# A change to a kernel

A Trainium2 kernel in Tile for eight cores. Each change is traced through the code before it is run; then its result is given, and at the end why.

## The reference

~~~python
import numpy as np
import jax
import jax.numpy as jnp
def _softmax(x, axis=-1):
    return jax.nn.softmax(x, axis=axis)
def _gelu(x):
    return jax.nn.gelu(x, approximate=True)
def _silu(x):
    return jax.nn.silu(x)
def _sigmoid(x):
    return jax.nn.sigmoid(x)
def _layernorm(x, axis=-1, eps=1e-05):
    m = jnp.mean(x, axis=axis, keepdims=True)
    v = jnp.var(x, axis=axis, keepdims=True)
    return (x - m) / jnp.sqrt(v + eps)
def _scatter_add(tgt, idx, src, axis=0):
    return tgt.at[idx].add(src)
def _segment_sum(src, seg, n):
    return jax.ops.segment_sum(src, seg, n)
kernel_name = 'mk_prb_d1_jaxref_r8_0a79ff'
def setup_float32(seed: int=0):
    np.random.seed(seed)
    _w = jnp.asarray
    def _L0_attn_setup():
        import jax, jax.numpy as jnp
        import numpy as np
        D_MODEL = 128
        N_HEADS = 16
        D_HEAD = 64
        LAMBDA_INIT = 0.8
        key = jax.random.key(0)
        ks = jax.random.split(key, 6)
        B, S = (2, 256)
        std = 0.02
        x = jax.random.normal(ks[0], (B, S, D_MODEL), dtype=jnp.float32)
        Wq = jax.random.normal(ks[1], (D_MODEL, 2 * N_HEADS * D_HEAD), dtype=jnp.float32) * std
        Wk = jax.random.normal(ks[2], (D_MODEL, 2 * N_HEADS * D_HEAD), dtype=jnp.float32) * std
        Wv = jax.random.normal(ks[3], (D_MODEL, 2 * N_HEADS * D_HEAD), dtype=jnp.float32) * std
        Wo = jax.random.normal(ks[4], (N_HEADS * D_HEAD, D_MODEL), dtype=jnp.float32) * std
        lq1 = jnp.zeros((D_HEAD,), dtype=jnp.float32)
        lk1 = jnp.zeros((D_HEAD,), dtype=jnp.float32)
        lq2 = jnp.zeros((D_HEAD,), dtype=jnp.float32)
        lk2 = jnp.zeros((D_HEAD,), dtype=jnp.float32)
        return {'x': x, 'Wq': Wq, 'Wk': Wk, 'Wv': Wv, 'Wo': Wo, 'lq1': lq1, 'lk1': lk1, 'lq2': lq2, 'lk2': lk2}
    _L0_attn_in = _L0_attn_setup()
    def _L0_ffn_setup():
        import jax, jax.numpy as jnp
        import numpy as np
        T, Z, D_DIM = (8, 256, 128)
        N_EXP, P_SLOT, H = (64, 32, 128)
        LN_EPS = 1e-05
        key = jax.random.key(0)
        k = jax.random.split(key, 5)
        s = 0.02
        return {'x': jax.random.normal(k[0], (T, Z, D_DIM), dtype=jnp.float32), 'phi_w': jax.random.normal(k[1], (N_EXP * P_SLOT, D_DIM), dtype=jnp.float32) * s, 'phi_b': jax.random.normal(k[2], (N_EXP * P_SLOT,), dtype=jnp.float32) * s, 'expert_w': jax.random.normal(k[3], (N_EXP, D_DIM, H), dtype=jnp.float32) * s, 'expert_b': jax.random.normal(k[4], (N_EXP, H), dtype=jnp.float32) * s}
    _L0_ffn_in = _L0_ffn_setup()
    _d = {'L0_attn_x': _L0_attn_in['x'], 'L0_attn_Wq': _L0_attn_in['Wq'], 'L0_attn_Wk': _L0_attn_in['Wk'], 'L0_attn_Wv': _L0_attn_in['Wv'], 'L0_attn_Wo': _L0_attn_in['Wo'], 'L0_attn_lq1': _L0_attn_in['lq1'], 'L0_attn_lk1': _L0_attn_in['lk1'], 'L0_attn_lq2': _L0_attn_in['lq2'], 'L0_attn_lk2': _L0_attn_in['lk2'], 'L0_ffn_phi_w': _L0_ffn_in['phi_w'], 'L0_ffn_phi_b': _L0_ffn_in['phi_b'], 'L0_ffn_expert_w': _L0_ffn_in['expert_w'], 'L0_ffn_expert_b': _L0_ffn_in['expert_b']}
    _x0 = _d['L0_attn_x']
    _d['L0_attn_x'] = jax.random.normal(jax.random.fold_in(jax.random.key(0), 1), (16, 256, 128), dtype=_x0.dtype)
    del _x0
    return _d
def reference_float32(L0_attn_x, L0_attn_Wq, L0_attn_Wk, L0_attn_Wv, L0_attn_Wo, L0_attn_lq1, L0_attn_lk1, L0_attn_lq2, L0_attn_lk2, L0_ffn_phi_w, L0_ffn_phi_b, L0_ffn_expert_w, L0_ffn_expert_b):
    def _L0_attn_ref(x, Wq, Wk, Wv, Wo, lq1, lk1, lq2, lk2):
        import jax, jax.numpy as jnp
        import numpy as np
        D_MODEL = 128
        N_HEADS = 16
        D_HEAD = 64
        LAMBDA_INIT = 0.8
        B, S, D = x.shape
        h, dh = (N_HEADS, D_HEAD)
        q = (x @ Wq).reshape(B, S, 2, h, dh)
        k = (x @ Wk).reshape(B, S, 2, h, dh)
        v = (x @ Wv).reshape(B, S, 2, h, dh)
        q1, q2 = (q[:, :, 0], q[:, :, 1])
        k1, k2 = (k[:, :, 0], k[:, :, 1])
        v1, v2 = (v[:, :, 0], v[:, :, 1])
        scale = 1.0 / jnp.sqrt(jnp.asarray(dh, dtype=x.dtype))
        lam = jnp.exp(jnp.dot(lq1, lk1)) - jnp.exp(jnp.dot(lq2, lk2)) + LAMBDA_INIT
        causal = jnp.tril(jnp.ones((S, S), dtype=bool))
        neg_inf = jnp.asarray(-1e+30, dtype=x.dtype)
        s1 = jnp.einsum('bshd,bthd->bhst', q1, k1) * scale
        s2 = jnp.einsum('bshd,bthd->bhst', q2, k2) * scale
        s1 = jnp.where(causal, s1, neg_inf)
        s2 = jnp.where(causal, s2, neg_inf)
        a1 = jax.nn.softmax(s1, axis=-1)
        a2 = jax.nn.softmax(s2, axis=-1)
        o = jnp.einsum('bhst,bthd->bshd', a1, v1) - lam * jnp.einsum('bhst,bthd->bshd', a2, v2)
        o = o.reshape(B, S, h * dh) * (1.0 - LAMBDA_INIT)
        return o @ Wo
    def _L0_ffn_ref(x, phi_w, phi_b, expert_w, expert_b):
        import jax, jax.numpy as jnp
        import numpy as np
        T, Z, D_DIM = (8, 256, 128)
        N_EXP, P_SLOT, H = (64, 32, 128)
        LN_EPS = 1e-05
        t, z, d = x.shape
        n = expert_w.shape[0]
        p = phi_w.shape[0] // n
        logits = (jnp.einsum('tzd,ed->tze', x, phi_w) + phi_b).reshape(t, z, n, p)
        D = jax.nn.softmax(logits, axis=3)
        C = jax.nn.softmax(logits, axis=2)
        X_tilde = jnp.einsum('tznp,tzd->npd', D, x)
        X_tilde = jnp.clip(X_tilde, -33000.0, 65000.0)
        mu = jnp.mean(X_tilde, axis=-1, keepdims=True)
        var = jnp.mean(jnp.square(X_tilde - mu), axis=-1, keepdims=True)
        X_tilde = (X_tilde - mu) * jax.lax.rsqrt(var + LN_EPS)
        X_tilde = jnp.tanh(X_tilde)
        Y_tilde = jnp.einsum('npd,ndH->npH', X_tilde, expert_w) + expert_b[:, None, :]
        Y = jnp.einsum('tznp,npH->tzH', C, Y_tilde)
        return Y
    x = L0_attn_x
    xn = _layernorm(x, axis=-1)
    x = x + _L0_attn_ref(xn, L0_attn_Wq, L0_attn_Wk, L0_attn_Wv, L0_attn_Wo, L0_attn_lq1, L0_attn_lk1, L0_attn_lq2, L0_attn_lk2) + _L0_ffn_ref(xn, L0_ffn_phi_w, L0_ffn_phi_b, L0_ffn_expert_w, L0_ffn_expert_b)
    return x
_drawn_inputs = setup_float32
def setup_float32(seed=0):
    import zlib
    import numpy as np
    out = dict(_drawn_inputs(seed))
    spreads = {'L0_attn_lq1': (0.0, 2.0),
     'L0_attn_lk1': (0.0, 2.0),
     'L0_attn_lq2': (0.0, 0.8),
     'L0_attn_lk2': (0.0, 0.8)}
    factors = {'L0_attn_Wq': 8.0,
     'L0_attn_Wk': 8.0,
     'L0_attn_Wv': 8.0,
     'L0_attn_Wo': 8.0,
     'L0_ffn_phi_b': 64.0,
     'L0_ffn_phi_w': 8.0,
     'L0_ffn_expert_w': 8.0,
     'L0_ffn_expert_b': 55.394}
    for name, (base, spread) in spreads.items():
        noise = np.random.default_rng([zlib.crc32(name.encode()), seed]).standard_normal(out[name].shape)
        drawn = base * np.exp(spread * noise) if base else spread * noise
        out[name] = jnp.asarray(drawn.astype(out[name].dtype))
    for name, factor in factors.items():
        out[name] = (out[name] * factor).astype(out[name].dtype)
    return out
def setup_inputs():
    return {k: jnp.asarray(v).astype(jnp.bfloat16) for k, v in setup_float32(0).items()}
def reference(**inputs):
    out = reference_float32(**{k: v.astype(jnp.float32) for k, v in inputs.items()})
    return jax.tree.map(lambda v: v.astype(jnp.bfloat16), out)
~~~

## The kernel

This version passes the check below. Parts that the changes do not touch are left out, as marked.

~~~python
import random
import concourse.bass as bass
import concourse.tile as tile
from concourse import libnrt, mybir
ALL = ("core_a", "core_b", "hbm")
GROUPS = [list(range(8))]
F32 = mybir.dt.float32
BF16 = mybir.dt.bfloat16
ALU = mybir.AluOpType
ACTF = mybir.ActivationFunctionType
E = mybir.EngineType
FFN = 1.0
BOOST = 20.0
BIAS = 0.1
ABIAS = 0.0
PBIAS = 0.3
WARM = 8
STEP = 1.1
SEEDS = (169797, 168491, 412841, 229603, 882490, 58984, 534946, 966328)
SHARE = 0.04
SIGMA = 2.0
LEAD = 6
GRAIN = 0.1
def input_shard_spec():
    return {
        "L0_attn_x": (ALL, None, None),
        "L0_ffn_expert_w": (ALL, None, None),
        "L0_ffn_expert_b": (ALL, None),
    }
def kernel(tc, ins, outs):
    nc = tc.nc
    x_in = ins["L0_attn_x"]
    out = outs[0]
    from contextlib import ExitStack
    with ExitStack() as es:
        cst = es.enter_context(tc.sbuf_pool(name="cst", bufs=1))
        big = es.enter_context(tc.sbuf_pool(name="big", bufs=1))
        pp = es.enter_context(tc.sbuf_pool(name="pp", bufs=10))
        slow = es.enter_context(tc.sbuf_pool(name="slow", bufs=1))
        ps_sc = es.enter_context(tc.psum_pool(name="ps_sc", bufs=2))
        ps_mm = es.enter_context(tc.psum_pool(name="ps_mm", bufs=4))
        def mm_tile(shape, dt, name):
            return ps_mm.tile(shape, dt, name=name, tag="mm")
        x_sb = cst.tile([128, 4, 128], BF16, name="x_sb")
        for b in range(2):
            nc.sync.dma_start(out=x_sb[:, 2 * b:2 * b + 2, :], in_=x_in[b, :, :].rearrange("(i p) d -> p i d", p=128))
        w_sb = {nm: big.tile([128, 2048], BF16, name=nm + "_sb") for nm in ("Wq", "Wk", "Wv")}
        def load_w(nm, half):
            r = slice(1024 * half, 1024 * half + 1024)
            nc.sync.dma_start(out=w_sb[nm][:, r], in_=ins["L0_attn_" + nm][:, r])
        load_w("Wq", 0)
        load_w("Wk", 0)
        lq = cst.tile([128, 4, 64], BF16, name="lq")
        for j, nm in enumerate(("lq1", "lq2", "lk1", "lk2")):
            nc.scalar.dma_start(out=lq[:, j, :], in_=ins["L0_attn_" + nm][:].partition_broadcast(128))
        phib_sb = cst.tile([16, 128], BF16, name="phib_sb")
        nc.scalar.dma_start(out=phib_sb[:], in_=ins["L0_ffn_phi_b"][:].rearrange("(c k) -> c k", k=128))
        load_w("Wq", 1)
        load_w("Wk", 1)
        load_w("Wv", 0)
        load_w("Wv", 1)
        phi_sb = big.tile([128, 16, 128], BF16, name="phi_sb")
        phi_src = ins["L0_ffn_phi_w"][:, :].rearrange("(c k) d -> k c d", k=128)
        nc.sync.dma_start(out=phi_sb[:, 0:8, :], in_=phi_src[:, 0:8, :])
        nc.sync.dma_start(out=phi_sb[:, 8:16, :], in_=phi_src[:, 8:16, :])
        wo_sb = big.tile([128, 8, 128], BF16, name="wo_sb")
        nc.sync.dma_start(out=wo_sb[:], in_=ins["L0_attn_Wo"][:, :].rearrange("(c k) d -> k c d", k=128))
        ew_sb = big.tile([128, 8, 128], BF16, name="ew_sb")
        nc.sync.dma_start(out=ew_sb[:], in_=ins["L0_ffn_expert_w"][:, :, :].rearrange("n d h -> d n h"))
        eb_sb = cst.tile([128, 2, 128], BF16, name="eb_sb")
        xq_sb = cst.tile([128, 4, 128], BF16, name="xq_sb")
        nc.sync.dma_start(out=xq_sb[:].rearrange("p (b a) d -> p b (a d)", b=2), in_=x_in[:, :, :].rearrange("b (p a) d -> p b (a d)", a=2))
        phir = phi_sb[0:1, :, :].rearrange("p c k -> p (c k)")
        for n in range(8):
            nc.sync.dma_start(out=eb_sb[32 * (n % 4):32 * (n % 4) + 32, n // 4, :],
                              in_=ins["L0_ffn_expert_b"][n, :].partition_broadcast(32))
        order = es.enter_context(tc.manual_schedule(engines={E.PE, E.DVE, E.Activation, E.Pool, E.SP}))
        ident = cst.tile([128, 128], BF16, name="ident")
        mhalf = cst.tile([128, 4], F32, name="mhalf")
        v_sb = big.tile([128, 4, 32, 65], BF16, name="v_sb")
        perm = cst.tile([128, 32, 4], BF16, name="perm")
        selc = cst.tile([128, 8, 64], BF16, name="selc")
        zsel = cst.tile([128, 96], BF16, name="zsel")
        onec = cst.tile([128, 128], BF16, name="onec")
        lexp = cst.tile([128, 2], F32, name="lexp")
        nc.vector.memset(ident[:], 0.0)
        nc.vector.memset(perm[:], 0.0)
        nc.vector.memset(onec[:], 1.0)
        nc.vector.memset(selc[:], 1.0)
        nc.scalar.activation(lexp[:], onec[:, 0:2], ACTF.Exp)
        nc.gpsimd.memset(mhalf[:], -0.5)
        nc.gpsimd.affine_select(out=ident[:], in_=ident[:], pattern=[[-1, 128]], compare_op=ALU.not_equal,
                                fill=1.0, base=0, channel_multiplier=1)
        nc.gpsimd.memset(v_sb[:, :, :, 64:65], 1.0)
        warm = mm_tile([128, 512], F32, "warm")
        for _ in range(WARM):
            nc.tensor.matmul(warm[:], lhsT=onec[:], rhs=selc[:].rearrange("k c m -> k (c m)"), start=True, stop=True)
        xn = cst.tile([128, 4, 128], BF16, name="xn")
        st = cst.tile([128, 4, 6], F32, name="st")
        mv = cst.tile([128, 4, 2], F32, name="mv")
        rstd = cst.tile([128, 4], F32, name="rstd")
        xnT = cst.tile([128, 512], BF16, name="xnT")
        def stats(b):
            for i in (2 * b, 2 * b + 1):
                nc.vector.bn_stats(out=st[:, i, :], in_=x_sb[:, i, :])
                nc.vector.bn_aggr(out=mv[:, i, :], in_=st[:, i, :])
            r = rstd[:, 2 * b:2 * b + 2]
            nc.vector.tensor_scalar(out=r, in0=mv[:, 2 * b:2 * b + 2, 1], scalar1=1e-5, scalar2=None, op0=ALU.add)
            nc.gpsimd.tensor_tensor(out=r, in0=r, in1=mhalf[:, 0:2], op=ALU.pow)
        def normed(b):
            xt_ps = mm_tile([128, 256], BF16, "xt_ps")
            for k in range(2):
                i = 2 * b + k
                nc.vector.tensor_scalar(out=xn[:, i, :], in0=x_sb[:, i, :], scalar1=mv[:, i, 0:1],
                                        scalar2=rstd[:, i:i + 1], op0=ALU.subtract, op1=ALU.mult)
                nc.tensor.transpose(xt_ps[:, 128 * k:128 * k + 128], xn[:, i, :], ident[:])
            nc.vector.tensor_copy(out=xnT[:, 256 * b:256 * b + 256], in_=xt_ps[:])
        stats(0)
        stats(1)
        nc.gpsimd.affine_select(out=perm[:], in_=perm[:], pattern=[[-1, 32], [-32, 4]], compare_op=ALU.not_equal,
                                fill=1.0, base=0, channel_multiplier=1)
        def late_constants():
            nc.gpsimd.affine_select(out=selc[:, :, 32:64], in_=selc[:, :, 32:64], pattern=[[128, 8], [-32, 32]],
                                    compare_op=ALU.is_ge, fill=0.0, base=0, channel_multiplier=1)
            nc.gpsimd.affine_select(out=selc[:, :, 32:64], in_=selc[:, :, 32:64], pattern=[[-128, 8], [32, 32]],
                                    compare_op=ALU.is_ge, fill=0.0, base=31, channel_multiplier=-1)
            nc.gpsimd.tensor_copy(out=zsel[:, 0:32], in_=ident[:, 32:64])
            nc.gpsimd.tensor_copy(out=zsel[:, 32:64], in_=ident[:, 96:128])
            nc.gpsimd.tensor_tensor(out=zsel[:, 64:96], in0=ident[:, 0:32], in1=ident[:, 64:96], op=ALU.add)
            nc.gpsimd.memset(gath_all[:].rearrange("p b r f -> p (b r f)").bitcast(F32), 0.0)
        LAMBDA_INIT = 0.8
        OUT_SCALE = 1.0 - LAMBDA_INIT
        lprod = cst.tile([128, 2, 64], F32, name="lprod")
        ldot = cst.tile([128, 2], F32, name="ldot")
        ndiff = cst.tile([128, 1], F32, name="ndiff")
        nlam = cst.tile([128, 1], F32, name="nlam")
        sel32 = cst.tile([128, 32], F32, name="sel32")
        def lambdas():
            nc.vector.tensor_tensor(out=lprod[:], in0=lq[:, 0:2, :], in1=lq[:, 2:4, :], op=ALU.mult)
            nc.vector.tensor_reduce(out=ldot[:], in_=lprod[:], axis=mybir.AxisListType.X, op=ALU.add)
            nc.scalar.activation(lexp[:], ldot[:], ACTF.Exp)
            nc.vector.tensor_tensor(out=ndiff[:], in0=lexp[:, 1:2], in1=lexp[:, 0:1], op=ALU.subtract)
            nc.vector.tensor_scalar(out=nlam[:], in0=ndiff[:], scalar1=-LAMBDA_INIT, scalar2=OUT_SCALE, op0=ALU.add, op1=ALU.mult)
        def selectors():
            nc.vector.tensor_reduce(out=sel32[:], in_=ident[:].rearrange("k (j m) -> k m j", j=4), axis=mybir.AxisListType.X, op=ALU.add)
            nc.vector.tensor_copy(out=selc[:, :, 0:32], in_=sel32[:].unsqueeze(1).broadcast_to([128, 8, 32]))
        ops = []
        POOLS = {"mm": 4, "sc": 2, "p": 10}
        SHAPES = {"sc": ([128, 2, 512], F32), "p": ([128, 2, 3, 128], BF16)}
        WHERE = {"mm": ps_mm, "sc": ps_sc, "p": pp}
        class Buf:
            def __init__(self, tag, name, shape=None, dt=None, kind=None):
                self.tag, self.name, self.kind = tag, name, kind
                self.shape, self.dt = SHAPES.get(tag, (shape, dt))
                self.users, self.end, self.tile = 0, 0.0, None
            def make(self):
                self.tile = WHERE[self.tag].tile(self.shape, self.dt, name=self.name, tag=self.tag)
        class Op:
            def __init__(self, fn, cost, deps=(), alloc=None, free=(), mode="full", lat=0.0, every=False, own=0.0):
                self.fn, self.cost, self.deps, self.alloc, self.free = fn, cost, list(deps), alloc, list(free)
                self.mode, self.lat, self.every, self.own = mode, lat, every, own
                for f in self.free:
                    f.users += 1
                self.end = self.prio = self.eng = None
                ops.append(self)
        class At:
            def __init__(self, t):
                self.end, self.lat = t - 0.19, 0.0
        def copy_to(dst, src, n, scale=None):
            def fn(eng):
                d, s_ = dst, src()
                if eng == "act":
                    if scale is None:
                        nc.scalar.copy(out=d, in_=s_)
                    else:
                        nc.scalar.activation(d, s_, ACTF.Copy, scale=scale)
                elif scale is None:
                    nc.vector.tensor_copy(out=d, in_=s_)
                else:
                    nc.vector.tensor_scalar(out=d, in0=s_, scalar1=scale, scalar2=None, op0=ALU.mult)
            ca = n / 1200 + 0.052 + (0.093 if scale is not None and not isinstance(scale, float) else 0.0)
            return fn, {"act": ca, "dve": n / 960 + 0.065}
        MM = 0.264
        dma = {nm: At(t) for nm, t in (("Wq0", 3.8), ("Wk0", 4.6), ("Wq1", 6.0), ("Wk1", 6.8), ("Wv0", 7.6), ("Wv1", 8.4),
                                       ("phi0", 9.8), ("phi1", 11.3), ("lq", 6.0))}
        xnT_op = {}
        qT = big.tile([128, 16, 512], BF16, name="qT")
        kT = big.tile([128, 16, 512], BF16, name="kT")
        qk_op = {}
        def project(c, parts):
            for b in parts:
                t = slice(256 * b, 256 * b + 256) if len(parts) == 1 else slice(0, 512)
                n = t.stop - t.start
                for w, dst in (("Wq", qT), ("Wk", kT)):
                    ps = Buf("mm", "qk", [128, n], F32)
                    m = Op(lambda e, ps=ps, w=w, t=t: nc.tensor.matmul(ps.tile[:], lhsT=w_sb[w][:, 128 * c:128 * c + 128], rhs=xnT[:, t], start=True, stop=True),
                           {"pe": MM * n / 512}, [dma[w + str(c // 8)]] + [xnT_op[k] for k in parts], alloc=ps)
                    fn, cost = copy_to(dst[:, c, t], lambda ps=ps: ps.tile[:], n)
                    v = Op(fn, cost, [m], free=[ps])
                    for k in parts:
                        qk_op.setdefault((c, k), []).append(v)
                if len(parts) == 2:
                    break
        v_op = {}
        def values(i, q):
            ps = Buf("mm", "vps", [128, 512], F32)
            m = Op(lambda e: nc.tensor.matmul(ps.tile[:], lhsT=xnT[:, 128 * i:128 * i + 128], rhs=w_sb["Wv"][:, 512 * q:512 * q + 512], start=True, stop=True),
                   {"pe": MM}, [dma["Wv" + str(q // 2)], xnT_op[i // 2]], alloc=ps)
            fn, cost = copy_to(v_sb[:, i, 8 * q:8 * q + 8, 0:64], lambda: ps.tile[:].rearrange("t (h d) -> t h d", d=64), 512,
                               scale=OUT_SCALE if q < 2 else nlam[:])
            v_op[i, q] = Op(fn, cost, [m] + ([nlam_op] if q >= 2 else []), free=[ps])
        phiT = big.tile([128, 2048], BF16, name="phiT")
        phib = cst.tile([128, 16], F32, name="phib")
        phi_op = {}
        def phi_t(g):
            pt = Buf("mm", "pt", [128, 1024], BF16)
            def fn(e):
                for c in range(8):
                    nc.tensor.transpose(pt.tile[:, 128 * c:128 * c + 128], phi_sb[:, 8 * g + c, :], ident[:])
            m = Op(fn, {"pe": 0.6}, [dma[f"phi{g}"]], alloc=pt)
            phi_op[g] = Op(lambda e: nc.vector.tensor_copy(out=phiT[:, 1024 * g:1024 * g + 1024], in_=pt.tile[:]), {"dve": 0.6}, [m], free=[pt])
        def phi_bias():
            pb = Buf("mm", "pb_ps", [128, 16], BF16)
            m = Op(lambda e: nc.tensor.transpose(pb.tile[:], phib_sb[:], ident[0:16, 0:16]), {"pe": 0.07}, [dma["lq"]], alloc=pb)
            phi_op["b"] = Op(lambda e: nc.vector.tensor_copy(out=phib[:], in_=pb.tile[:]), {"dve": 0.08}, [m], free=[pb])
        eT = big.tile([128, 16, 512], BF16, name="eT")
        e_op = {}
        def logits(c):
            lg = Buf("mm", "lg", [128, 512], F32, "act")
            m = Op(lambda e: nc.tensor.matmul(lg.tile[:], lhsT=phiT[:, 128 * c:128 * c + 128], rhs=xnT[:], start=True, stop=True),
                   {"pe": MM}, [phi_op[c // 8], xnT_op[0], xnT_op[1]], alloc=lg)
            e_op[c] = Op(lambda e: nc.scalar.activation(eT[:, c, :], lg.tile[:], ACTF.Exp, bias=phib[:, c:c + 1]), {"act": 0.575},
                         [m, phi_op["b"]], free=[lg])
        rc = cst.tile([128, 512], BF16, name="rc")
        rall = cst.tile([128, 4, 96], BF16, name="rall")
        rrep = cst.tile([128, 4, 4, 32], BF16, name="rrep")
        ssb = cst.tile([128, 512], BF16, name="ssb")
# ... lines 238 to 240 left out
            def part(lo, hi):
                def fn(e):
                    for c in range(lo, hi):
                        r = slice(64 * (c % 2), 64 * (c % 2) + 64)
                        nc.tensor.matmul(sums.tile[r, :], lhsT=selc[:, c // 2, :], rhs=eT[:, c, :], start=(c < 2), stop=(c >= 14),
                                         skip_group_check=True)
                return fn
# ... lines 248 to 252 left out
            def fz(e):
                for k in range(4):
                    nc.tensor.matmul(zs.tile[:, k, :], lhsT=ssb[:, 128 * k:128 * k + 128], rhs=zsel[:], start=True, stop=True)
            n_op["zs"] = zo = Op(fz, {"pe": 0.22}, [ev, const_op], alloc=zs)
            def recip(i):
                def fn(e):
                    with nc.allow_low_precision(reason="softmax normaliser in bf16"):
                        nc.vector.reciprocal(out=rall[:, i, :], in_=zs.tile[:, i, :])
                return fn
# ... lines 262 to 266 left out
            def fr(e):
                for i in range(4):
                    nc.tensor.matmul(rp.tile[:, 128 * i:128 * i + 128], lhsT=rrep[:, i, :, :].rearrange("z a p -> z (a p)"), rhs=ident[:], start=True, stop=True)
# ... lines 270 to 272 left out
        dz = big.tile([128, 4, 16, 128], BF16, name="dz")
# ... lines 274 to 276 left out
            def fn(e):
                for c in range(8):
                    nc.tensor.transpose(tp.tile[:, c, :], eT[:, 8 * h + c, 128 * i:128 * i + 128], perm[:].rearrange("k a m -> k (a m)"))
            m = Op(fn, {"pe": 0.55}, [e_op[c] for c in range(8 * h, 8 * h + 8)] + [const_op, n_op[i - 1] if i else n_op["zs"]], alloc=tp)
            def scale(e):
                for q in range(2):
                    nc.vector.tensor_tensor(
                        out=dz[:, i, 8 * h + q:8 * h + 8:2, :].rearrange("z c (p n) -> z c p n", n=4),
                        in0=tp.tile[:, q:8:2, :].rearrange("z c (p n) -> z c p n", n=4),
                        in1=rall[:, i, 32 * q + 16 * h:32 * q + 16 * h + 16].rearrange("z (c n) -> z c n", n=4).unsqueeze(2).broadcast_to([128, 4, 32, 4]),
                        op=ALU.mult)
            d_op.append(Op(scale, {"dve": 0.68}, [m, n_op[i]], free=[tp]))
        xp = big.tile([128, 8, 256], BF16, name="xp")
        xr = big.tile([128, 8, 256], BF16, name="xr")
        x_op = []
        def xtilde(g):
            xps = Buf("mm", "xps", [128, 4, 128], F32)
            def fn(e):
                for c in range(4):
                    for i in range(4):
                        nc.tensor.matmul(xps.tile[:, c, :], lhsT=dz[:, i, 4 * g + c, :], rhs=xn[:, i, :], start=(i == 0), stop=(i == 3))
            m = Op(fn, {"pe": 1.08}, d_op, alloc=xps)
            fn, cost = copy_to(xp[:, 2 * g:2 * g + 2, :], lambda: xps.tile[:].rearrange("k (a c) d -> k a (c d)", a=2), 512)
            x_op.append(Op(fn, cost, [m], free=[xps]))
        class Exchange:
            def __init__(self, dsts, deps):
                self.dsts = dsts
                self.opened = Op(self.enter, {"pool": 0.1}, deps)
            def enter(self, e):
                self.cm = tc.collective(replica_groups=GROUPS, shared_outs=self.dsts, sems=len(self.dsts))
                self.cc = self.cm.__enter__()
            def leave(self):
                self.cm.__exit__(None, None, None)
            def broadcast(self, src, deps, **pattern):
                def fn(e):
                    (recv,) = self.cc.sems
                    inc = self.cc.remote_dma_broadcast_einops(self.dsts[0], src, remote_sem=recv, **pattern)
                    self.cc.wait_inc(recv, inc, acquire=self.dsts)
                    self.leave()
                return Op(fn, {"pool": 0.15}, deps + [self.opened], lat=3.3)
            def to_rank0(self, k, src):
                def core(logical, arm):
                    return libnrt.PhysicalAddress.from_phys(libnrt.logical_to_physical_core_id(logical, arm.node_id_4), node_id=arm.node_id_4)
                for arm in tc.SwitchCoreId([E.Pool]):
                    r = arm.logical % 8
                    dst = core(arm.logical - r, arm)
                    self.cc.remote_dma(self.dsts[k][:, r, :], src, remote_sem=self.cc.sems[k], pid=dst.pnc, routing_id=dst.rid,
                                       dma_engine_mask=libnrt.get_dma_mask_from_physical(arm.pa.phys, dst.phys))
                    if r == 0:
                        masks = [libnrt.get_dma_mask_from_physical(core(arm.logical + q, arm).phys, dst.phys) for q in range(8)]
                        self.cc.wait_inc(self.cc.sems[k], sum(m.bit_count() for m in masks), acquire=[self.dsts[k]])
        ct = big.tile([128, 16, 512], BF16, name="ct")
        c_op = []
        def combine(g):
            def fn(e):
                nc.vector.tensor_tensor(out=ct[:, 2 * g:2 * g + 2, :], in0=eT[:, 2 * g:2 * g + 2, :],
                                        in1=rc[:].unsqueeze(1).broadcast_to([128, 2, 512]), op=ALU.mult)
            c_op.append(Op(fn, {"dve": 0.605}, [n_op["rc"], e_op[2 * g], e_op[2 * g + 1]]))
        ya = big.tile([128, 8, 256], BF16, name="ya")
        xc = cst.tile([128, 2, 128], F32, name="xc")
        st2 = cst.tile([128, 2, 6], F32, name="st2")
        mv2 = cst.tile([128, 2, 2], F32, name="mv2")
        rstd2 = cst.tile([128, 2], F32, name="rstd2")
        nmu2 = cst.tile([128, 2], F32, name="nmu2")
        xt = cst.tile([128, 2, 128], BF16, name="xt")
        xtT = cst.tile([128, 2, 32, 4], BF16, name="xtT")
        yo = cst.tile([128, 256], BF16, name="yo")
        def experts(arrived):
            xs = Buf("mm", "xs_ps", [128, 2, 128], F32)
            def f0(k):
                for r in range(8):
                    nc.tensor.matmul(xs.tile[:, k, :], lhsT=ident[:], rhs=xr[:, r, 128 * k:128 * k + 128], start=(r == 0 and k == 0), stop=(r == 7),
                                     skip_group_check=True)
            def f1(k):
                nc.vector.tensor_scalar(out=xc[:, k, :], in0=xs.tile[:, k, :], scalar1=-33000.0, scalar2=65000.0, op0=ALU.max, op1=ALU.min)
                nc.vector.bn_stats(out=st2[:, k, :], in_=xc[:, k, :])
                nc.vector.bn_aggr(out=mv2[:, k, :], in_=st2[:, k, :])
                if k == 1:
                    nc.vector.tensor_scalar(out=rstd2[:], in0=mv2[:, :, 1], scalar1=1e-5, scalar2=None, op0=ALU.add)
            def f3(e):
                nc.vector.scalar_tensor_tensor(out=nmu2[:], in0=mv2[:, :, 0], scalar=-1.0, in1=rstd2[:], op0=ALU.mult, op1=ALU.mult)
            def f4(e):
                for k in range(2):
                    nc.scalar.activation(xt[:, k, :], xc[:, k, :], ACTF.Tanh, bias=nmu2[:, k:k + 1], scale=rstd2[:, k:k + 1])
            a0 = Op(lambda e: f0(0), {"pe": 0.53}, [arrived], alloc=xs)
            a1 = Op(lambda e: f0(1), {"pe": 0.53}, [a0])
            ex = Exchange([ya[:]], [a1])
            a = Op(lambda e: f1(0), {"dve": 0.73}, [a0], free=[xs])
            a = Op(lambda e: f1(1), {"dve": 0.93}, [a, a1], free=[xs])
            a = Op(lambda e: nc.gpsimd.tensor_tensor(out=rstd2[:], in0=rstd2[:], in1=mhalf[:, 0:2], op=ALU.pow), {"pool": 0.67}, [a])
            a = Op(f3, {"dve": 0.08}, [a])
            a = Op(f4, {"act": 0.5}, [a])
            xtp = Buf("mm", "xtT_ps", [128, 2, 128], BF16)
            def f5(e):
                for k in range(2):
                    nc.tensor.transpose(xtp.tile[:, k, :], xt[:, k, :], ident[:])
            a = Op(f5, {"pe": 0.2}, [a], alloc=xtp)
            a = Op(lambda e: nc.vector.tensor_copy(out=xtT[:].rearrange("d k p n -> d k (p n)"), in_=xtp.tile[:]), {"dve": 0.2}, [a], free=[xtp])
            yp = Buf("mm", "y_ps", [128, 2, 128], F32)
            def f7(e):
                for k in range(2):
                    for n in range(4):
                        nc.tensor.matmul(yp.tile[32 * n:32 * n + 32, k, :], lhsT=xtT[:, k, :, n], rhs=ew_sb[:, 4 * k + n, :], start=True, stop=True)
            a = Op(f7, {"pe": 0.3}, [a], alloc=yp, mode="quarter")
            a = Op(lambda e: nc.vector.tensor_tensor(out=yo[:], in0=yp.tile[:].rearrange("k a d -> k (a d)"), in1=eb_sb[:].rearrange("k a d -> k (a d)"), op=ALU.add),
                   {"dve": 0.34}, [a], free=[yp])
            return ex.broadcast(yo[:], [a], repeat="R p f -> S p R f")
        gath_all = big.tile([128, 2, 8, 256], BF16, name="gath_all")
        gath = [gath_all[:, b, :, :] for b in range(2)]
        o = [big.tile([128, 2, 32, 64], BF16, name=f"o{b}") for b in range(2)]
        oc = [big.tile([128, 2, 8, 128], BF16, name=f"oc{b}") for b in range(2)]
        oT = big.tile([128, 8, 512], BF16, name="oT")
        pairs = [(h, br) for h in range(8) for br in range(2)]
        steps = [(0, *pairs[j]) for j in range(LEAD)]
        for j in range(16):
            steps.append((1, *pairs[j]))
            if j + LEAD < 16:
                steps.append((0, *pairs[j + LEAD]))
        rden_all = cst.tile([128, 32, 2, 2, 1], F32, name="rden_all")
        def pv_block(b, c, p, pv):
            for j in range(2):
                v0 = v_sb[:, 2 * b, bass.ds(2 * c + j, 1), :].rearrange("t e d -> t (e d)")
                v1 = v_sb[:, 2 * b + 1, bass.ds(2 * c + j, 1), :].rearrange("t e d -> t (e d)")
                nc.tensor.matmul(pv[:, 0, j, :], lhsT=p[:, j, 0, :], rhs=v0, start=True, stop=True)
                nc.tensor.matmul(pv[:, 1, j, :], lhsT=p[:, j, 1, :], rhs=v0, start=True, stop=False)
                nc.tensor.matmul(pv[:, 1, j, :], lhsT=p[:, j, 2, :], rhs=v1, start=False, stop=True)
            return pv
        def invert(pv, rden):
            nc.vector.reciprocal(out=rden, in_=pv[:, :, :, 64:65])
        def normalise(b, c, pv, rden):
            nc.vector.tensor_tensor(out=o[b][:, :, bass.ds(2 * c, 2), :], in0=pv[:, :, :, 0:64],
                                    in1=rden.broadcast_to([128, 2, 2, 64]), op=ALU.mult)
        def add_branches(eng, b, h):
            eng.tensor_tensor(out=oc[b][:, :, bass.ds(h, 1), :].rearrange("s a h d -> s a (h d)"),
                              in0=o[b][:, :, bass.ds(2 * h, 2), :].rearrange("s a h d -> s a (h d)"),
                              in1=o[b][:, :, bass.ds(2 * h + 16, 2), :].rearrange("s a h d -> s a (h d)"), op=ALU.add)
        def out_t(b, h, otp):
            for a in range(2):
                nc.tensor.transpose(otp[:, 128 * a:128 * a + 128], oc[b][:, a, bass.ds(h, 1), :].rearrange("s h d -> s (h d)"), ident[:])
        def out_c(b, h, otp, eng="dve"):
            (nc.scalar.copy if eng == "act" else nc.vector.tensor_copy)(out=oT[:, bass.ds(h, 1), 256 * b:256 * b + 256].rearrange("k h t -> k (h t)"), in_=otp)
        s_op, norm_op, t_op, chain = {}, {}, {}, {}
        def attention(s):
            b, h, br = steps[s]
            c = h + 8 * br
            t0 = 256 * b
            sc, p, pv = Buf("sc", "sc"), Buf("p", "p"), Buf("mm", "pv", [128, 2, 2, 65], F32, "dve")
            def fs(e):
                for j in range(2):
                    r = slice(64 * j, 64 * j + 64)
                    nc.tensor.matmul(sc.tile[:, j, 0:256], lhsT=kT[r, c, t0:t0 + 128], rhs=qT[r, c, t0:t0 + 256], start=True, stop=True)
                for j in range(2):
                    r = slice(64 * j, 64 * j + 64)
                    nc.tensor.matmul(sc.tile[:, j, 256:384], lhsT=kT[r, c, t0 + 128:t0 + 256], rhs=qT[r, c, t0 + 128:t0 + 256], start=True, stop=True)
            s_op[s] = Op(fs, {"pe": 0.2}, qk_op[c, b], alloc=sc, mode="row")
            x = Op(lambda e: nc.scalar.activation(p.tile[:].rearrange("t j a s -> t j (a s)"), sc.tile[:, :, 0:384], ACTF.Exp, scale=0.125),
                   {"act": 0.692}, [s_op[s]], alloc=p, free=[sc])
            m = Op(lambda e: nc.gpsimd.affine_select(out=p.tile[:, :, 0:3:2, :], in_=p.tile[:, :, 0:3:2, :], pattern=[[0, 2], [0, 2], [1, 128]],
                                                     compare_op=ALU.is_ge, fill=0.0, base=0, channel_multiplier=-1), {"pool": 0.58}, [x])
            w = Op(lambda e: pv_block(b, c, p.tile, pv.tile), {"pe": 0.21}, [m, v_op[2 * b, c // 4], v_op[2 * b + 1, c // 4]], alloc=pv, free=[p])
            inv = Op(lambda e: invert(pv.tile, rden_all[:, s, :, :, :]), {"dve": 0.09}, [w], lat=-0.06)
            norm_op[s] = Op(lambda e: normalise(b, c, pv.tile, rden_all[:, s, :, :, :]), {"dve": 0.335}, [inv], free=[pv])
            chain[s] = [s_op[s], x, m, w, inv, norm_op[s]]
            if br == 1:
                last = s == 31
                a = Op(lambda e: add_branches(nc.vector if e == "dve" else nc.gpsimd, b, h), {"dve": 0.2} if last else {"pool": 0.63, "dve": 0.2},
                       [norm_op[s], norm_op[steps.index((b, h, 0))]])
                otp = Buf("mm", "otp", [128, 256], BF16)
                t = Op(lambda e: out_t(b, h, otp.tile), {"pe": 0.14}, [a], alloc=otp)
                t_op[b, h] = Op(lambda e: out_c(b, h, otp.tile[:], e), {"act": 0.27, "dve": 0.2}, [t], free=[otp])
        bad = cst.tile([128, 11], BF16, name="bad")
        LO, HI = 1e-18, 1e18
        def count_bad(k, x, n, dt=F32):
            lim = cst.tile([128, n], dt, name=f"lim{k}")
            nc.vector.tensor_scalar(out=lim[:], in0=x, scalar1=LO, scalar2=HI, op0=ALU.max, op1=ALU.min)
            with nc.allow_low_precision(reason="a count that is only compared with zero"):
                nc.vector.tensor_tensor(out=lim[:], in0=lim[:], in1=x, op=ALU.not_equal)
                nc.vector.tensor_reduce(out=bad[:, k:k + 1], in_=lim[:], axis=mybir.AxisListType.X, op=ALU.add)
        def mark_bad(x):
            lim = cst.tile([128, 8], F32, name="lim3")
            nc.vector.tensor_scalar(out=lim[:], in0=x, scalar1=LO, scalar2=HI, op0=ALU.max, op1=ALU.min)
            nc.vector.tensor_tensor(out=bad[:, 3:11], in0=lim[:], in1=x, op=ALU.not_equal)
        def flag(n, name, deps):
            f_ps = Buf("mm", name + "_ps", [1, n], F32)
            f_sb = cst.tile([1, 1], mybir.dt.int32, name=name)
            m = Op(lambda e: nc.tensor.matmul(f_ps.tile[:], lhsT=onec[:, 0:1], rhs=bad[:, 0:n], start=True, stop=True), {"pe": 0.05}, deps, alloc=f_ps)
            def fn(e):
                with nc.allow_low_precision(reason="a count that is only compared with zero"):
                    nc.vector.tensor_reduce(out=f_sb[:], in_=f_ps.tile[:], axis=mybir.AxisListType.X, op=ALU.add)
            return f_sb, Op(fn, {"dve": 0.08}, [m], free=[f_ps], lat=0.2)
        scr = gath_all[:].rearrange("p b r f -> p (b r f)").bitcast(F32)
        def scratch_banks():
            t = ps_sc.tile(*SHAPES["sc"], name="two", tag="sc")
            return [t[:, k, :] for k in range(2)]
        def group_softmax(i, view, dst, buf, two):
            lg = buf
            for q in range(4):
                ps = two[q % 2]
                nc.tensor.matmul(ps[:], lhsT=xnT[:, bass.ds(128 * i, 128)], rhs=phiT[:, 512 * q:512 * q + 512], start=True, stop=False)
                nc.tensor.matmul(ps[:], lhsT=onec[0:1, :], rhs=phir[:, 512 * q:512 * q + 512], start=False, stop=True)
                nc.vector.tensor_copy(out=lg[:, 512 * q:512 * q + 512], in_=ps[:])
            lv = lg.rearrange(view, p=32)
            g = lv.shape[1]
            r = slow.tile([128, g], F32, name="r_s", tag="r_s")
            rb = r[:].unsqueeze(2).broadcast_to(list(lv.shape))
            nc.vector.tensor_reduce(out=r[:], in_=lv, axis=mybir.AxisListType.X, op=ALU.max)
            nc.vector.tensor_tensor(out=lv, in0=lv, in1=rb, op=ALU.subtract)
            nc.scalar.activation(lg, lg, ACTF.Exp)
            nc.vector.tensor_reduce(out=r[:], in_=lv, axis=mybir.AxisListType.X, op=ALU.add)
            nc.vector.reciprocal(out=r[:], in_=r[:])
            nc.vector.tensor_tensor(out=lv, in0=lv, in1=rb, op=ALU.mult)
            nc.vector.tensor_copy(out=dst, in_=lg.rearrange("z (c n p) -> z c n p", n=4, p=32))
        def xtilde_mm(xps, c, i, j):
            nc.tensor.matmul(xps[:, c, :], lhsT=dz[:, i, j, :], rhs=xn[:, i, :], start=(i == 0), stop=(i == 3))
        def safe_dispatch(f_sb):
            rv = nc.values_load(f_sb[0:1, 0:1], min_val=0, max_val=1 << 24)
            with tc.If(rv > 0, preferred_fallthrough_block=False):
                two = scratch_banks()
                with tc.For_i(0, 4, 1) as i:
                    group_softmax(i, "z (n p) -> z n p", dz[:, bass.ds(i, 1), :, :].rearrange("z i c (p n) -> z (i c) n p", n=4), scr, two)
                for g in range(4):
                    xps = two[g % 2][:].rearrange("k (c d) -> k c d", c=4)
                    for c in range(4):
                        for i in range(4):
                            xtilde_mm(xps, c, i, 4 * g + c)
                    nc.vector.tensor_copy(out=xp[:, 2 * g:2 * g + 2, :], in_=xps.rearrange("k (a c) d -> k a (c d)", a=2))
        dzt = dz[:, 1:4, :, :].rearrange("z i c m -> z (i c m)")
        def safe_tail(bt, f_sb):
            rv = nc.values_load(f_sb[0:1, 0:1], min_val=0, max_val=1 << 24)
            with tc.If(rv > 0, preferred_fallthrough_block=False):
                two = scratch_banks()
                with tc.For_i(2 * bt, 2 * bt + 2, 1) as i:
                    group_softmax(i, "z (n p) -> z p n", dz[:, 0, :, :].rearrange("z c (n p) -> z c n p", n=4), dzt[:, 0:4096].bitcast(F32), two)
                    for g in range(2):
                        tp = two[g][:].bitcast(BF16)
                        for c in range(8):
                            nc.tensor.transpose(tp[:, 128 * c:128 * c + 128], dz[:, 0, 8 * g + c, :], ident[:])
                        nc.vector.tensor_copy(out=ct[:, 8 * g:8 * g + 8, bass.ds(128 * i, 128)], in_=tp.rearrange("k (c t) -> k c t", c=8))
                with tc.For_i(0, 16, 1) as c:
                    qs, ks = dz[:, 0, 0:4, :].rearrange("z c m -> z (c m)"), dz[:, 0, 4:8, :].rearrange("z c m -> z (c m)")
                    nc.vector.tensor_copy(out=qs, in_=qT[:, bass.ds(c, 1), :].rearrange("k c t -> k (c t)"))
                    nc.vector.tensor_copy(out=ks, in_=kT[:, bass.ds(c, 1), :].rearrange("k c t -> k (c t)"))
                    for b in (bt,):
                        t0 = 256 * b
                        ss = dz[:, 1, 0:12, :].rearrange("z c m -> z (c m)").bitcast(F32).rearrange("k (j a s) -> k j a s", j=2, a=3)
                        for j in range(2):
                            r = slice(64 * j, 64 * j + 64)
                            for a in range(2):
                                n = 128 * a + 128
                                nc.tensor.matmul(two[j][:, 128 * a:128 * a + n], lhsT=qs[r, t0 + 128 * a:t0 + 128 * a + 128],
                                                 rhs=ks[r, t0:t0 + n], start=True, stop=True)
                        for j in range(2):
                            nc.scalar.activation(ss[:, j, :, :].rearrange("t a s -> t (a s)"), two[j][:, 0:384], ACTF.Copy, scale=0.125)
                        nc.gpsimd.affine_select(out=ss[:, :, 0:3:2, :], in_=ss[:, :, 0:3:2, :], pattern=[[0, 2], [0, 2], [-1, 128]],
                                                compare_op=ALU.is_ge, fill=-1e30, base=0, channel_multiplier=1)
                        mx = slow.tile([128, 2, 2], F32, name="mx", tag="mx")
                        sv = ss.rearrange("t j a s -> t j (a s)")
                        for a in range(2):
                            blk = sv[:, :, 128 * a:256 * a + 128]
                            nc.vector.tensor_reduce(out=mx[:, a, :], in_=blk, axis=mybir.AxisListType.X, op=ALU.max)
                            nc.vector.tensor_tensor(out=blk, in0=blk, in1=mx[:, a, :].unsqueeze(2).broadcast_to(list(blk.shape)), op=ALU.subtract)
                        pb = pp.tile([128, 2, 3, 128], BF16, name="pb", tag="p")
                        nc.scalar.activation(pb[:], ss, ACTF.Exp)
                        pt_ps = two[0][:].bitcast(BF16)[:, 0:768].rearrange("t (k s) -> t k s", k=6)
                        for k in range(6):
                            nc.tensor.transpose(pt_ps[:, k, :], pb[:, k // 3, k % 3, :], ident[:])
                        p = pp.tile([128, 2, 3, 128], BF16, name="ps_", tag="p")
                        nc.vector.tensor_copy(out=p[:].rearrange("t j a s -> t (j a) s"), in_=pt_ps)
                        rd_s = slow.tile([128, 2, 2, 1], F32, name="rd_s", tag="rd_s")
                        pv = two[1][:, 0:260].rearrange("s (a j d) -> s a j d", a=2, j=2)
                        pv_block(b, c, p, pv)
                        invert(pv, rd_s[:])
                        normalise(b, c, pv, rd_s[:])
                with tc.For_i(0, 8, 1) as h:
                    add_branches(nc.vector, bt, h)
                    out_t(bt, h, two[0][:].bitcast(BF16)[:, 0:256])
                    out_c(bt, h, two[0][:].bitcast(BF16)[:, 0:256])
                acc = two[0][:, 0:256].rearrange("p (a d) -> p a d", a=2)
                nc.tensor.matmul(two[0][:, 0:256], lhsT=ident[:], rhs=xq_sb[:, 2 * bt:2 * bt + 2, :].rearrange("t a d -> t (a d)"),
                                 start=True, stop=False, skip_group_check=True)
                with tc.For_i(0, 16, 1) as c:
                    for a in range(2):
                        nc.tensor.matmul(acc[:, a, :], lhsT=ct[:, bass.ds(c, 1), 256 * bt + a:256 * bt + 256:2].rearrange("k c t -> k (c t)"),
                                         rhs=ya[:].rearrange("k r (h d) -> k (r h) d", h=2)[:, bass.ds(c, 1), :].rearrange("k c d -> k (c d)"),
                                         start=False, stop=False, skip_group_check=True)
                with tc.For_i(0, 8, 1) as h:
                    for a in range(2):
                        nc.tensor.matmul(acc[:, a, :], lhsT=oT[:, bass.ds(h, 1), 256 * bt + a:256 * bt + 256:2].rearrange("k c t -> k (c t)"),
                                         rhs=wo_sb[:, bass.ds(h, 1), :].rearrange("k c d -> k (c d)"), start=False, stop=True, skip_group_check=True)
                nc.vector.tensor_copy(out=res[bt][:], in_=acc)
        fin, f_op = {}, {}
        def ffn_out(b, a, deps):
            t0 = 256 * b
            if a == 0:
                fin[b] = Buf("mm", "fin", [128, 2, 128], F32)
            def fn(e):
                for c in range(16):
                    nc.tensor.matmul(fin[b].tile[:, a, :], lhsT=ct[:, c, t0 + a:t0 + 256:2], rhs=ya[:, c // 2, 128 * (c % 2):128 * (c % 2) + 128],
                                     start=(a == 0 and c == 0), stop=False, skip_group_check=True)
            f_op[b, a] = Op(fn, {"pe": 1.08}, deps + ([f_op[b, 0]] if a else []), alloc=fin[b] if a == 0 else None)
        def proj(b, h):
            t0 = 256 * b
            def fn(e):
                for a in range(2):
                    nc.tensor.matmul(fin[b].tile[:, a, :], lhsT=oT[:, h, t0 + a:t0 + 256:2], rhs=wo_sb[:, h, :], start=False,
                                     stop=(h == 7), skip_group_check=True)
            return Op(fn, {"pe": 0.14}, [t_op[b, h], f_op[b, 0], f_op[b, 1]])
        res = [cst.tile([128, 2, 128], BF16, name=f"res{b}") for b in range(2)]
        def result(b):
            nc.vector.tensor_tensor(out=res[b][:], in0=fin[b].tile[:], in1=xq_sb[:, 2 * b:2 * b + 2, :], op=ALU.add)
        def send(b):
            fx.to_rank0(b, res[b][:].rearrange("p a d -> p (a d)"))
            if b == 1:
                fx.leave()
        def store(b):
            ov = out[:, :, :].flatten_outer_dims().rearrange("(r b p a) d -> b p r (a d)", r=8, b=2, a=2)
            nc.sync.dma_start(out=ov[b], in_=gath[b])
        normed(0)
        xnT_op[0] = At(5.7)
        xnT_op[1] = Op(lambda e: normed(1), {"dve": 1.1}, own=6.0)
        nlam_op = Op(lambda e: lambdas(), {"dve": 0.9}, [dma["lq"], xnT_op[1]])
        sel_op = Op(lambda e: selectors(), {"dve": 0.45}, [nlam_op])
        const_op = Op(lambda e: late_constants(), {"pool": 3.6})
        chunk = [h + 8 * br for h, br in pairs]
        for j in range(16):
            if j < 3:
                project(chunk[j], (0,))
                project(chunk[j], (1,))
            else:
                project(chunk[j], (0, 1))
        for q in (0, 2, 1, 3):
            for i in range(4):
                values(i, q)
# ... lines 610 to 631 left out
        S = [[s for s in range(32) if steps[s][0] == b] for b in range(2)]
# ... lines 633 to 663 left out
        def rank(op):
            if op.prio is None:
                op.prio = 0.0
                op.prio = min(op.cost.values()) + op.lat + max([rank(n) + lag for n, lag in succ.get(id(op), [])], default=0.0)
            return op.prio
# ... lines 669 to 678 left out
        def shaken(seeds):
            prio = [op.prio for op in ops]
            for seed in seeds:
                r = random.Random(seed)
                for k in range(len(prio)):
                    if r.random() < SHARE:
                        prio[k] += r.gauss(0.0, SIGMA)
            return prio
# ... lines 687 to 773 left out
~~~

## The check

Each version is built for the chip and then run in the instruction-level simulator with its race detector on. The run must end, and the outputs must be finite and agree with the reference within bounds. A version can fail by a data race, a semaphore race, a deadlock, NaN or inf, wrong values, a read of memory that it has not written, or a refusal by the build. The simulator fills memory that was never written with NaN and refuses most reads of bytes that still belong to an earlier tile. Tile gives a tile its slot at its first write; tiles of one tag take their slots in the order in which the code first writes them, while other ready work may be reordered; a deadlock over slots is found when the kernel is built.

## Change 1, to the kernel above

~~~diff
--- before.py
+++ after.py
@@ -103,6 +103,7 @@
         def stats(b):
             for i in (2 * b, 2 * b + 1):
                 nc.vector.bn_stats(out=st[:, i, :], in_=x_sb[:, i, :])
+            for i in (2 * b, 2 * b + 1):
                 nc.vector.bn_aggr(out=mv[:, i, :], in_=st[:, i, :])
             r = rstd[:, 2 * b:2 * b + 2]
             nc.vector.tensor_scalar(out=r, in0=mv[:, 2 * b:2 * b + 2, 1], scalar1=1e-5, scalar2=None, op0=ALU.add)
@@ -445,7 +446,7 @@
                 t = Op(lambda e: out_t(b, h, otp.tile), {"pe": 0.14}, [a], alloc=otp)
                 t_op[b, h] = Op(lambda e: out_c(b, h, otp.tile[:], e), {"act": 0.27, "dve": 0.2}, [t], free=[otp])
         bad = cst.tile([128, 11], BF16, name="bad")
-        LO, HI = 1e-18, 1e18
+        LO, HI = 5.0, 6.0
         def count_bad(k, x, n, dt=F32):
             lim = cst.tile([128, n], dt, name=f"lim{k}")
             nc.vector.tensor_scalar(out=lim[:], in0=x, scalar1=LO, scalar2=HI, op0=ALU.max, op1=ALU.min)
@@ -500,6 +501,7 @@
                         for i in range(4):
                             xtilde_mm(xps, c, i, 4 * g + c)
                     nc.vector.tensor_copy(out=xp[:, 2 * g:2 * g + 2, :], in_=xps.rearrange("k (a c) d -> k a (c d)", a=2))
+                nc.vector.memset(scr, 0.0)
         dzt = dz[:, 1:4, :, :].rearrange("z i c m -> z (i c m)")
         def safe_tail(bt, f_sb):
             rv = nc.values_load(f_sb[0:1, 0:1], min_val=0, max_val=1 << 24)
~~~

### Trace

1. Hunks in diff order.
 - `stats(b)`: one loop of `bn_stats`/`bn_aggr` pairs becomes two loops. Touches `st[:, i, :]`, `mv[:, i, :]`.
 - `LO, HI`: 1e-18, 1e18 become 5.0, 6.0. Touches the limits in `count_bad` and `mark_bad`, hence the flags.
 - `safe_dispatch`: adds `nc.vector.memset(scr, 0.0)` inside the `If`, after the g loop. Touches all of `gath_all`.

2. `stats(0)` now runs `bn_stats` i=0, 1, then `bn_aggr` i=0, 1; `stats(1)` uses 2, 3. Each `st` slice is written before it is read, and `rstd` follows both. DVE read-after-write needs a semaphore, which Tile generates from tile accesses. Closed.

3. What do the limits do? `lim = min(max(x, 5), 6)`, then `not_equal` against x. Any value outside [5, 6] counts 1. The callers are in left-out lines, but sums over many exponentials and reciprocals do not all lie in that band. The flags should be positive, so both safe branches run. The fast results are still computed. The question becomes whether the branches are correct when taken.

4. Flag range: a sum over 128 partitions and a few hundred columns per entry stays near 10^5, below `max_val=1 << 24`. Bf16 rounding cannot turn a positive count into zero. `rv > 0` holds.

5. `safe_dispatch`, i=0, 1, 3: each q writes a bank of 512 fp32 with start=True, then adds the bias with start=False; q=0..3 alternates `two[0]`, `two[1]`. `scr` receives columns 0..2047, all before any read. The view `z n p` reduces over p, which is reference D (axis=3). The destination stores (p n) within each chunk, the order that `perm` gives the fast path. `phir` is row 0 of `phi_sb`; its bias load is not among the printed lines, so that value cannot be checked.

6. X-tilde: for each g, c=0..3 uses disjoint 128-column groups of one bank, each with i=0..3 completed before the next start=True. A later start clears bits, not finished sums. The copy to `xp` has the fast path's layout.

7. New memset: `scr` is [128, 2048] F32, 4096 bf16 of `gath_all`, 8 KiB per partition. DVE may write it, and it allocates nothing. Its predecessors, the `dst` copy from `lg` and the ACT exponentials, touch the same tile, so Tile orders it after them. It also removes the fp32 halves that could read as bf16 NaN in `store(b)`.

8. Can it erase arrived results? A peer calls `to_rank0` only after its tail, which consumes `ya`; `ya` needs every rank's broadcast from `yo`, which consumes the `xr` exchange fed by each `xp`. The memset sits in the branch that makes `xp`, treated as one scheduling unit, so rank 0's memset comes ahead of its write of `yo` in VectorE's queue. On rank 0 all r slots of `gath[b]` are then filled. The opening of `fx` is left out and cannot be checked.

9. `safe_tail`, softmax: view `z p n` reduces over n, reference C. `dzt[:, 0:4096]` is 2048 fp32 in dz slices 1 and 2; dst is slice 0, disjoint. bt=0 covers i=0, 1 and ct columns 0:256; bt=1 covers i=2, 3.

10. Attention, c=0, 8, 15: j=0 rows 0:64 go to `two[0]`, j=1 rows 64:128 to `two[1]`, so row tiles use separate banks. a=0 fills 0:128, a=1 fills 128:384. `affine_select` keeps s-t >= 0 on blocks 0 and 2, the diagonal blocks. Row maxima cover 0:128 and 128:384. Six transposes take 1536 bytes of `two[0]`; `pv` takes 1040 bytes of `two[1]`. In `pv_block`, each start/stop pair is finished before the next start. Is the scale lost? No: `v_sb` already holds `OUT_SCALE` or `nlam`.

11. `add_branches`, `out_t`, `out_c` for h=0..7 fill `oT` for this b only. In `acc`, the identity matmul with start=True writes all 256 columns from `xq_sb`; later matmuls use start=False into that bank, 16 for ct·ya and 8 for oT·Wo per a. Does `ya` view match? (r h) index c gives r=c//2, h=c%2, as `ffn_out` uses. `res[bt]` is overwritten with the same quantity as `result`, residual included.

12. Does forcing the loops stall anything? Every rank has out-of-band values and takes the same branches, and the printed branches hold no remote wait. Scratch slots were already allocated in the built code.

13. Weighing: the change forces the fallback and cleans its scratch. The riskiest new access is the memset over `gath_all`; the `xp` dependence through both exchanges places it before arrivals. Residual risk lies in the unseen bias load, `fx` opening and the never-before-taken branches. A pass is expected; failing that, a race or wrong values.

Verdict before the run: it passes the check (chance of passing: 82 in 100).

### Result

The version passed the check.

## Why change 1 passed

A near version produced NaN or inf:

~~~text
concourse.bass_interp.WorkerFailure: Worker process crashed during simulation: 4 (exit code 1), 8 (exit code 1)
Worker 4 raised bass_rust.NonfiniteError: gath_all_225 has 513 nan elements, 0.1956939697265625%
(The other workers' errors are in this exception's `raised`, and on stderr.)
~~~

From that version to this one:

~~~diff
--- before.py
+++ after.py
@@ -104,4 +104,5 @@
             for i in (2 * b, 2 * b + 1):
                 nc.vector.bn_stats(out=st[:, i, :], in_=x_sb[:, i, :])
+            for i in (2 * b, 2 * b + 1):
                 nc.vector.bn_aggr(out=mv[:, i, :], in_=st[:, i, :])
             r = rstd[:, 2 * b:2 * b + 2]
@@ -501,4 +502,5 @@
                             xtilde_mm(xps, c, i, 4 * g + c)
                     nc.vector.tensor_copy(out=xp[:, 2 * g:2 * g + 2, :], in_=xps.rearrange("k (a c) d -> k a (c d)", a=2))
+                nc.vector.memset(scr, 0.0)
         dzt = dz[:, 1:4, :, :].rearrange("z i c m -> z (i c m)")
         def safe_tail(bt, f_sb):
~~~

The risk sits in `gath_all`, which has two uses. It is the bf16 buffer that `store(b)` sends out, and through `scr` it is the fp32 logits buffer of `group_softmax`. `late_constants` zeroes it early, but with `LO, HI = 5.0, 6.0` the dispatch branch is evidently taken, and its last trip leaves fp32 softmax values in all 2048 words per partition.

The printed code fills `gath[b]` only on the core where `r == 0`; the other cores keep these leftovers. Here `wait_inc` declares a count, which this core's later accesses of the acquired buffer wait for, and the join of the arms pads the other cores up to that count, so on them the wait brings no bytes. Read as bf16, the low half of an fp32 word is close to random bits, and about one pattern in 256 has an all-ones exponent, which is NaN unless the mantissa is zero.

The near version's message fits. 513 elements at 0.1956939697265625% means 262144 elements, the size of one `gath[b]` (128 x 8 x 256). Half are low halves, 131072, and 131072 / 256 = 512, close to the 513 found. The message does not name the reader, but `store(b)` is the only printed instruction that reads `gath_all` as bf16.

`nc.vector.memset(scr, 0.0)` closes this. The other line that differs, in `stats`, only reorders the statistics and does not touch `gath_all`. The memset follows the last use of `scr`, since `safe_tail` works in `dzt`. It lies inside the `If`, a discrete unit for the scheduler that also writes `xp`, so on the receiving core it should precede any arrival, because peers send results only after the `xr` and `ya` exchanges. The deciding rules, the aliasing and the lack of arrivals on the other cores, come from the code; the NaN comes from the message.

The trace in hindsight. The forecast was right. Step 7 decided it: the memset "also removes the fp32 halves that could read as bf16 NaN in `store(b)`". That is the near version's fault, though the step did not add that cores other than the receiver never have `gath` overwritten. Step 8 gave the ordering against arrivals. 

Step 3 rested on left-out callers of `count_bad` and `mark_bad`. Step 5 left the bias load open, and step 8 the opening of `fx`. The "never-before-taken branches" of step 13 was a guess; the near version's NaN count indicates that the dispatch branch ran there. The pass settles these doubts for the simulator. No chip run is shown.

To carry over. When a change makes a fallback branch run that borrows an output buffer as scratch under a wider dtype, check on every core, not just the receiving one, what bytes remain there when the buffer is next read in its own dtype, and that any clearing comes after the last scratch use and before remote data arrives.
